# A change to a kernel

A Trainium2 kernel in raw Bass. Each change is traced through the code before it is run; then its result is given, and at the end why.

## The inputs

From the reference program:

~~~python
kernel_name = 'mk_conv_attn_hybrid_d2_conv_nchw512_r4_95f944'
~~~

The reference program's inputs, by name, type and shape:

~~~text
x: float32 [16, 128, 16, 16]
L0_conv_K_w: float32 [49, 128]
L0_conv_K_b: float32 [49]
L0_conv_conv0_w: float32 [128, 128]
L0_conv_conv0_b: float32 [128]
L0_conv_ln_w: float32 [128, 7, 7]
L0_conv_ln_b: float32 [128, 7, 7]
L0_conv_conv1_w: float32 [128, 128]
L0_conv_conv1_b: float32 [128]
L1_ffn_router_w: float32 [128, 8]
L1_ffn_router_b: float32 [8]
L1_ffn_w1: float32 [8, 128, 256]
L1_ffn_b1: float32 [8, 256]
L1_ffn_wg: float32 [8, 256, 256]
L1_ffn_bg: float32 [8, 256]
L1_ffn_wv: float32 [8, 256, 256]
L1_ffn_bv: float32 [8, 256]
L1_ffn_w2: float32 [8, 256, 128]
L1_ffn_b2: float32 [8, 128]
~~~

## The kernel

This version passes the check below. Parts that the changes do not touch are left out, as marked.

~~~python
from contextlib import ExitStack
import numpy as np
import concourse.bass as bass
from concourse import mybir
F32 = mybir.dt.float32
BF16 = mybir.dt.bfloat16
F32R = mybir.dt.float32r
U32 = mybir.dt.uint32
I32 = mybir.dt.int32
ALU = mybir.AluOpType
ACT = mybir.ActivationFunctionType
AX = mybir.AxisListType
P = 128
BATCH, C, SIDE_IN, TAPS = 16, 128, 16, 7
HW = SIDE_IN * SIDE_IN
# ... lines 16 to 18 left out
PAIRS = BATCH // 2
CHUNKS = HW // P
TILES = 2 * CHUNKS
PAIR_TOKENS = 2 * HW
TOKENS = BATCH * HW
EXPERTS, HID = 8, 256
# ... lines 25 to 33 left out
ROWS = EXPERTS * REGION + P
ROW = C + 4
SPLIT = 5
HALVES = ((0, SPLIT), (SPLIT, PAIRS))
# ... lines 38 to 41 left out
def constants():
    k = np.arange(P)
    ident = np.eye(P)
    group = (k[:, None] // GROUP == k[None, :] // GROUP) / GROUP
    mean = np.full((P, P), 1.0 / (C * KK))
    before = (k[:, None] < k[None, :]).astype(np.float64)
# ... lines 48 to 50 left out
    pos = np.arange(HW)
# ... lines 52 to 65 left out
    inv = np.zeros((P, 4, HW))
    inv[:WIDE, 0], inv[:WIDE, 1] = re[:, :WIDE].T, im[:, :WIDE].T
    inv[:BOTH, 2], inv[:BOTH, 3] = both(re, -re).T, both(im, im).T
    return {"ident": ident, "group": group, "mean": mean, "before": before,
            "fwd": fwd, "tapf": tapf, "inv": inv.reshape(P, -1)}
WIDTHS = {"ident": P, "group": P, "mean": P, "before": P, "fwd": CHUNKS * (2 * WIDE + BOTH),
          "tapf": 2 * WIDE + 2 * BOTH, "inv": 4 * HW}
STARTS = dict(zip(WIDTHS, np.cumsum([0] + list(WIDTHS.values())).tolist()))
CONST_COLS = sum(WIDTHS.values())
# ... lines 75 to 79 left out
def build(nc, a_in, out):
# ... lines 81 to 85 left out
    with ctx:
        rows_dram = [nc.dram_tensor(f"rows_dram{k}", (ROWS, ROW), F32, kind="Internal").ap() for k in range(2)]
        moe_dram = [nc.dram_tensor(f"moe_dram{k}", (2 * TOKENS, C), F32, kind="Internal").ap() for k in range(2)]
        const = sb("const", [P, CONST_COLS])
        def cst(name):
            return const[:, STARTS[name]:STARTS[name] + WIDTHS[name]]
        ident, group_avg, mean_all = cst("ident"), cst("group"), cst("mean")
# ... lines 93 to 98 left out
        before = sb("before", [P, P], BF16)
# ... lines 100 to 120 left out
        xt = sb("xt", [P, PAIRS, TILES, C])
# ... lines 122 to 135 left out
        kexp = sb("kexp", [P, HW])
        ktot = sb("ktot", [P, 1])
        krec = sb("krec", [P, 1])
        kprob = sb("kprob", [P, HW])
# ... lines 140 to 162 left out
        e_attn = sb("e_attn", [P, 2, CHUNKS, HW])
        asum = sb("asum", [P, 2, CHUNKS])
        arec = sb("arec", [P, 2, CHUNKS])
        t2 = sb("t2", [P, PAIRS, TILES, C])
# ... lines 167 to 173 left out
        iota8 = sb("iota8", [P, EXPERTS])
        dest = sb("dest", [P, PAIRS, TILES, 2], U32)
# ... lines 176 to 184 left out
        base = sb("base", [P, PAIRS + 2, EXPERTS])
# ... lines 186 to 189 left out
        banks = [ctx.enter_context(nc.psum_tensor(f"bank{i}", [P, 512], F32)) for i in range(8)]
        bank_k, bank_t, bank_b, bank_o, bank_s0, bank_s1, bank_d0, bank_d1 = banks
        bank_s = (bank_s0, bank_s1)
        bank_d = (bank_d0, bank_d1)
# ... lines 194 to 198 left out
        ld_bias = sem("ld_bias")
        ld_c1b, ld_router = sem("ld_c1b"), sem("ld_router")
        ld_w2, ld_b2 = sem("ld_w2"), sem("ld_b2")
        ld_bg = [sem("ld_bg0"), sem("ld_bg1")]
        router_sub, router_done = sem("router_sub"), sem("router_done")
        bgt_psum, bgt_done = sem("bgt_psum"), sem("bgt_done")
        const_ready = sem("const_ready")
        iota_ready = sem("iota_ready")
        gn_step = sem("gn_step")
        gn_mv_done, gn_avg, gn_e2_done = sem("gn_mv_done"), sem("gn_avg"), sem("gn_e2_done")
        gn_avg2, gn_var_done, gn_rstd_done, g_done = sem("gn_avg2"), sem("gn_var_done"), sem("gn_rstd_done"), sem("g_done")
        gn_bias_done = sem("gn_bias_done")
        wmul_psum, whigh_done, wlow_done = sem("wmul_psum"), sem("whigh_done"), sem("wlow_done")
        wdiff_done, wbias_done = sem("wdiff_done"), sem("wbias_done")
        keys_done, gt_psum, gt_done = sem("keys_done"), sem("gt_psum"), sem("gt_done")
        key_step = sem("key_step")
        kshift_done, kexp_done, krec_done, kprob_done = sem("kshift_done"), sem("kexp_done"), sem("krec_done"), sem("kprob_done")
        pt_psum, pt_done, fraw_psum, fraw_done = sem("pt_psum"), sem("pt_done"), sem("fraw_psum"), sem("fraw_done")
        conv0_psum, f0_done, fmean_psum, fcen_done = sem("conv0_psum"), sem("f0_done"), sem("fmean_psum"), sem("fcen_done")
        fsqs_done, fvar_psum, fvar_done, frstd_done = sem("fsqs_done"), sem("fvar_psum"), sem("fvar_done"), sem("frstd_done")
        flw_done, fln_done, frelu_done = sem("flw_done"), sem("fln_done"), sem("frelu_done")
        filt_psum, filt_done = sem("filt_psum"), sem("filt_done")
        ghat_psum, ghat_done = sem("ghat_psum"), sem("ghat_done")
        what_psum, zhat_done = sem("what_psum"), sem("zhat_done")
        prod_done = sem("prod_done")
        conv_psum, t1_done = sem("conv_psum"), sem("t1_done")
        ln_step = sem("ln_step")
        ln_var_done, ln_rstd_done = sem("ln_var_done"), sem("ln_rstd_done")
        z_done, zt_psum, qt_done = sem("z_done"), sem("zt_psum"), sem("qt_done")
        score_psum, e_done = sem("score_psum"), sem("e_done")
        arec_done, attn_psum, t2_done = sem("arec_done"), sem("attn_psum"), sem("t2_done")
        ln2_step = sem("ln2_step")
        ln2_var_done, ln2_rstd_done = sem("ln2_var_done"), sem("ln2_rstd_done")
        z2_done, row2_done, z2t_psum, z2t_done = sem("z2_done"), sem("row2_done"), sem("z2t_psum"), sem("z2t_done")
        logit_psum, logits_done = sem("logit_psum"), sem("logits_done")
        route_step = sem("route_step")
        lshift_done, lexp_done, either_done = sem("lshift_done"), sem("lexp_done"), sem("either_done")
        rank_psum, base_done, pos_done, row_done = sem("rank_psum"), sem("base_done"), sem("pos_done"), sem("row_done")
        sent = [sem("sent0"), sem("sent1")]
        STAGES = 7
        rounds = PAIRS + STAGES - 3
        LAST = PAIRS - 1
# ... lines 241 to 247 stand in the diff
        def stages(i):
            return [p if 0 <= p < PAIRS else None for p in range(i, i - STAGES, -1)]
        def through(i, stage):
            return min(max(i - stage + 1, 0), PAIRS)
        N, A, B, D, E = 0, 1, 2, 4, 5
        CC = 3
        expert_rounds = list(range(1, EXPERTS + 1))
        def experts_through(i):
            return sum(r <= i for r in expert_rounds)
        def expert_in(i):
            return experts_through(i) - 1 if i in expert_rounds else None
        def after(eng, semaphore, count):
            if count > 0:
                eng.wait_ge(semaphore, count)
        with nc.Block() as block:
            @block.sync
            def _(sp):
                def load_x(p):
                    sp.dma_start(xc[:, p % 2, :].rearrange("c (b n) -> c b n", b=2),
                                 a_in["x"][2 * p:2 * p + 2].rearrange("b c n -> c b n")).then_inc(ld_x[p % 2], 16)
                def load_w(e):
                    sp.dma_start(wgv[:, e % 2, :, 0:HID],
                                 a_in["wg"][e].rearrange("(h p) f -> p h f", p=P)).then_inc(ld_w[e % 2], 16)
                    sp.dma_start(wgv[:, e % 2, :, HID:2 * HID],
                                 a_in["wv"][e].rearrange("(h p) f -> p h f", p=P)).then_inc(ld_w[e % 2], 16)
                    sp.dma_start(w1t[:, e % 2, :, :],
                                 a_in["w1t"][e].rearrange("(h p) d -> p h d", p=P)).then_inc(ld_w[e % 2], 16)
                load_x(0)
                sp.dma_start(const[:, 0:STARTS["fwd"]], a_in["const"][:, 0:STARTS["fwd"]]).then_inc(ld_c1, 16)
                sp.dma_start(small[:, :], a_in["small"]).then_inc(ld_c1, 16)
                load_x(1)
                load_w(0)
                sp.dma_start(const[:, STARTS["fwd"]:CONST_COLS], a_in["const"][:, STARTS["fwd"]:CONST_COLS]).then_inc(ld_c2, 16)
                load_w(1)
                def load_bg(e):
                    sp.dma_start(bg_row[0:1, e % 2, :].rearrange("o (r f) -> o r f", f=P),
                                 bgt[4 * e:4 * e + 4, :]).then_inc(ld_bg[e % 2], 16)
                sp.wait_ge(bgt_done, 1)
                load_bg(0)
                load_bg(1)
                def reload_w(x):
                    sp.wait_ge(wmul_psum, x - 1)
# ... lines 290 to 292 left out
                for p in range(2, PAIRS):
                    sp.wait_ge(g_done, p - 1)
# ... lines 295 to 297 left out
                    if p < 2 + PAIRS // 2:
# ... lines 299 to 304 left out
            def _(pool):
# ... lines 306 to 308 left out
                pool.iota(iota8[:, :], pattern=[[1, EXPERTS]], base=0, channel_multiplier=0,
                          allow_small_or_imprecise_dtypes=True).then_inc(iota_ready, 1)
                for k in (0, SPLIT + 1):
                    pool.iota(base[:, k, :], pattern=[[REGION, EXPERTS]], base=0, channel_multiplier=0,
                              allow_small_or_imprecise_dtypes=True).then_inc(iota_ready, 1)
                pool.iota(dest[:, :, :, :], pattern=[[TILES, PAIRS], [1, TILES], [TOKENS, 2]],
                          base=0, channel_multiplier=PAIRS * TILES).then_inc(iota_ready, 1)
                pool.wait_ge(iota_ready, 5)
                experts["constants"](pool)
                def dispatch(f, tiles):
                    for t in tiles:
                        for k in range(2):
                            pool.indirect_dma_start(
                                rows_dram[f >= SPLIT], bass.IndirectOffsetOnAxis(ap=slot[:, f % 2, 2 * t + k:2 * t + k + 1], axis=0),
                                row[:, f % 2, t, k, :], None).then_inc(sent[f % 2], 16)
                for i in range(rounds):
# ... lines 325 to 332 left out
                    if n is not None:
                        pool.wait_ge(gn_var_done, n + 1)
                        after(pool, g_done, n - 1)
                        pool.tensor_tensor(gn_rstd[:, n % 2, :], gn_var[:, :], minus_half[:, 0:2], ALU.pow).then_inc(gn_rstd_done, 1)
                    if c is not None:
                        pool.wait_ge(ln_var_done, c + 1)
                        after(pool, z_done, c)
# ... lines 340 to 344 left out
                    if d is not None:
                        pool.wait_ge(ln2_var_done, d + 1)
                        after(pool, z2_done, d)
                        pool.tensor_tensor(ln2_rstd[:, :], ln2_var[:, :], minus_half[:, :], ALU.pow).then_inc(ln2_rstd_done, 1)
                dispatch(LAST - 1, range(1, TILES))
                def last_dispatch(t):
                    pool.wait_ge(row_done, PAIRS)
                    pool.wait_ge(row2_done, PAIRS)
                    dispatch(LAST, range(t, t + 1))
                experts["gpsimd"](pool, last_dispatch)
            @block.scalar
            def _(act):
# ... lines 357 to 362 left out
                def router_input(e):
                    act.wait_ge(z2t_psum, e + 1)
                    after(act, logit_psum, e)
                    act.activation(z2t[:, :], bank_t[:, :], ACT.Copy).then_inc(z2t_done, 1)
# ... lines 367 to 373 left out
                for i in range(rounds):
                    n, a, b, c, d, e, _ = stages(i)
                    x = expert_in(i)
                    if a is not None:
# ... lines 378 to 380 left out
                        act.activation(gt[:, a % 2, :, :].rearrange("p h c -> p (h c)"), bank_t[:, :], ACT.Copy).then_inc(gt_done, 1)
# ... lines 382 to 384 left out
                    if b is not None:
# ... lines 386 to 388 left out
                        for s in range(2):
                            last = act.activation(f0[:, s, :], bank_b[:, s * KK:(s + 1) * KK], ACT.Identity, bias=c0_b,
                                                  accum_out=fsum[:, s:s + 1])
                        last.then_inc(f0_done, 1)
                    if d is not None:
                        act.wait_ge(zt_psum, d + 1)
                        after(act, score_psum, 2 * d)
                        act.activation(qt[:, :], bank_t[:, :], ACT.Tanh).then_inc(qt_done, 1)
# ... lines 397 to 409 left out
                    if a is not None:
                        act.wait_ge(kshift_done, a + 1)
                        after(act, kprob_done, a)
                        act.activation(kexp[:, :], bank_k[:, 0:HW], ACT.Exp, bias=kshift[:, 0:1], accum_out=ktot[:, 0:1]).then_inc(kexp_done, 1)
# ... lines 414 to 420 left out
                    if d is not None:
                        after(act, attn_psum, d)
                        after(act, arec_done, d)
                        for s in range(2):
                            act.wait_ge(score_psum, 2 * d + s + 1)
                            for h in range(CHUNKS):
                                act.activation(e_attn[:, s, h, :], bank_s[s][:, h * HW:(h + 1) * HW], ACT.Exp,
# ... lines 428 to 433 left out
                    if a is not None:
                        act.wait_ge(pt_psum, a + 1)
                        after(act, fraw_psum, a)
                        act.activation(pt[:, :, :].rearrange("p h k -> p (h k)"), bank_k[:, HW:2 * HW], ACT.Copy).then_inc(pt_done, 1)
# ... lines 438 to 440 left out
                    if a is not None:
                        act.wait_ge(fraw_psum, a + 1)
                        after(act, conv0_psum, a - 1)
                        act.activation(fraw[:, a % 2, :, :], bank_k[:, 0:2 * KKP].rearrange("p (s k) -> p s k", s=2)[:, :, 0:KK],
# ... lines 445 to 448 left out
                    if n is not None:
# ... lines 450 to 452 left out
                        for s in range(2):
                            last = act.activation(gbuf[:, n % 2, s * HW:(s + 1) * HW], xc[:, n % 2, s * HW:(s + 1) * HW], ACT.Identity,
                                                  scale=gn_rstd[:, n % 2, s:s + 1], bias=gn_bias[:, n % 2, s:s + 1])
                        last.then_inc(g_done, 1)
                experts["scalar"](act, lambda: router_input(LAST), lambda: second_row(LAST), lambda: weights_exp(LAST))
            @block.vector
            def _(dve):
# ... lines 460 to 500 left out
                def rest_products(c):
                    dve.wait_ge(ghat_done, 2 * c + 2)
                    dve.wait_ge(what_psum, 2 * c + 2)
                    dve.tensor_tensor(zhat[0:BOTH, 2:4, :], bank_d1[0:BOTH, :].rearrange("p (r c) -> p r c", r=2),
                                      spread(ghat[0:BOTH, c % 2, 2, :], 1, 2), ALU.mult).then_inc(zhat_done, 1)
                def rows_of(e):
# ... lines 507 to 512 left out
                    last.then_inc(z2_done, 1)
                def logits_of(e):
                    source = bank_t if e == LAST else bank_b
# ... lines 516 to 529 left out
                def chosen_of(e):
                    dve.wait_ge(route_step, 7 * e + 2)
                    for t in range(TILES):
                        last = dve.tensor_tensor(chosen[:, t, :, :], spread(iota8[:, :], 1, 2),
# ... lines 534 to 547 left out
                def positions_of(e):
                    source = bank_t if e == LAST else bank_b
                    dve.wait_ge(rank_psum, e + 1)
                    after(dve, base_done, e)
                    dve.tensor_tensor(base[:, base_at(e) + 1, :], base[:, base_at(e), :], source[:, 96:96 + EXPERTS], ALU.add).then_inc(base_done, 1)
                    dve.tensor_tensor(pos[:, :, :], source[:, 64:96].rearrange("p (t e) -> p t e", t=TILES),
                                      spread(base[:, base_at(e), :], 1, TILES), ALU.add).then_inc(pos_done, 1)
# ... lines 555 to 565 left out
                def last_pair(j):
                    if j == 2:
                        rows_of(LAST)
                    if j == 10:
                        logits_of(LAST)
                    if j == 11:
                        best_of(LAST)
                    if j == 12:
                        best_index_of(LAST)
                    if j == 13:
                        chosen_of(LAST)
                    if j == 14:
                        either_of(LAST)
                    if j == 16:
                        exp_sum_of(LAST)
                    if j == 17:
                        exp_reciprocal_of(LAST)
                    if j == 18:
                        weights_of(LAST)
                    if j == 19:
                        positions_of(LAST)
                    if j == 20:
                        chosen_positions_of(LAST)
                    if j == 21:
                        slots_of(LAST)
                    if j == 22:
                        slot_indices_of(LAST)
# ... lines 593 to 600 left out
                for i in range(rounds):
                    n, a, b, c, d, e, _ = stages(i)
# ... lines 603 to 605 left out
                        dve.tensor_copy(before[:, :], cst("before")).then_inc(const_ready, 1)
# ... lines 607 to 611 left out
                    if b is not None:
                        dve.wait_ge(fmean_psum, b + 1)
                        after(dve, fsqs_done, b)
                        dve.tensor_tensor(fcen[:, :, :], f0[:, :, :], spread(bank_b[:, 128:130], 2, KK), ALU.subtract).then_inc(fcen_done, 1)
                    if a is not None:
                        dve.wait_ge(keys_done, a + 1)
                        dve.reduce_max(kmax[:, :], bank_k[:, 0:HW], AX.X).then_inc(key_step, 1)
                    if e is not None:
                        rows_of(e)
                        if e == LAST - 1:
# ... lines 622 to 642 left out
                    if n is not None:
                        dve.wait_ge(ld_x[n % 2], 16 * (n // 2 + 1))
                        for s in range(2):
                            last = dve.bn_stats(gn_raw[:, n % 2, s, :], xc[:, n % 2, s * HW:(s + 1) * HW])
# ... lines 647 to 661 left out
                    if b is not None:
                        dve.wait_ge(fvar_psum, b + 1)
                        dve.tensor_scalar(fvar[:, :], bank_b[:, 132:134], EPS, None, ALU.add).then_inc(fvar_done, 1)
# ... lines 665 to 671 left out
                    if n is not None:
                        dve.wait_ge(gn_avg, n + 1)
                        dve.tensor_tensor(gn_dev[:, :], gn_mv[:, n % 2, :, 0], bank_d1[:, 0:2], ALU.subtract).then_inc(gn_step, 1)
                        dve.tensor_copy(gn_mean[:, n % 2, :], bank_d1[:, 0:2])
# ... lines 676 to 693 left out
                    if c is not None:
# ... lines 695 to 697 left out
                        dve.tensor_tensor(t1[:, c % 2, :, :].rearrange("p t c -> p (t c)"), bank_o[:, :],
# ... lines 699 to 701 left out
                    if n is not None:
                        dve.wait_ge(gn_avg2, n + 1)
                        dve.tensor_scalar(gn_var[:, :], bank_d1[:, 4:6], EPS, None, ALU.add).then_inc(gn_var_done, 1)
# ... lines 705 to 709 left out
                    if n is not None:
                        dve.wait_ge(gn_rstd_done, n + 1)
                        after(dve, g_done, n - 1)
# ... lines 713 to 715 left out
                        dve.wait_ge(e_done, 4 * (d + 1))
                        dve.reciprocal(arec[:, :, :], asum[:, :, :]).then_inc(arec_done, 1)
                    if e is not None:
                        slots_of(e)
                    if b is not None:
                        if b == 0:
                            dve.wait_ge(ld_c1b, 16)
                        dve.wait_ge(filt_psum, b + 1)
                        after(dve, what_psum, 2 * b)
                        dve.tensor_tensor(filt[:, :, :], bank_b[0:KK, 256:512].rearrange("k (s c) -> k s c", s=2),
                                          spread(c1_b[:, :], 1, 2), ALU.add).then_inc(filt_done, 1)
                    if e is not None:
                        slot_indices_of(e)
                    if c is not None:
                        dve.wait_ge(ln_rstd_done, c + 1)
                        after(dve, attn_psum, c - 1)
                        for t in range(TILES):
                            last = dve.tensor_scalar(z[:, c % 2, t, :], t1[:, c % 2, t, :], ln_mv[:, t, 0:1], ln_rstd[:, t:t + 1],
                                                     ALU.subtract, ALU.mult)
                        last.then_inc(z_done, 1)
                    if d is not None:
                        dve.wait_ge(arec_done, d + 1)
                        dve.wait_ge(attn_psum, d + 1)
                        for t in range(TILES):
                            h, s = divmod(t, 2)
                            last = dve.scalar_tensor_tensor(t2[:, d, t, :], bank_o[:, t * C:(t + 1) * C], arec[:, s, h:h + 1],
                                                            t1[:, d % 2, t, :], ALU.mult, ALU.add)
                        last.then_inc(t2_done, 1)
                        dve.wait_ge(t2_done, d + 1)
                        layer_norm_stats(t2[:, d], ln2_raw, ln2_mv, ln2_var, ln2_step, ln2_var_done, d)
                    if e == SPLIT - 1:
                        experts["tables"](dve, 0)
                    if x is not None and a is None:
                        weight_bias(x)
                        low_part(x)
                    if i == 0:
                        dve.wait_ge(bgt_psum, 1)
                        dve.tensor_copy(bgt[:, :], bank_b[0:EXPERTS * 4, 0:P]).then_inc(bgt_done, 1)
                    if expert_in(i + 1) is not None:
                        weight_differences(expert_in(i + 1))
                experts["vector"](dve, last_pair)
# ... lines 757 to 762 stand in the diff
                            last = pe.matmul(bank_s[r // 2][0:tile_rows[r], r % 2 * 2 * C:(r % 2 + 1) * 2 * C],
                                             fwd[:, h, tile_cols[r]], gt[:, b % 2, h, :],
# ... lines 765 to 773 stand in the diff
                def router(i, e):
# ... lines 775 to 784 stand in the diff
                def ranks(i, e):
                    bank = bank_t if e == LAST else bank_b
                    if e == 0:
                        pe.wait_ge(const_ready, 1)
                    pe.wait_ge(either_done, e + 1)
                    after(pe, fvar_done, through(i, B))
                    place = bank[:, 64:64 + (TILES + 1) * EXPERTS].rearrange("p (t e) -> p t e", e=EXPERTS)
                    pe.matmul(place, before[:, :], either[:, :, :], start=True, stop=False)
                    for u in range(TILES):
                        last = pe.matmul(place[:, u + 1:, :], ones[:, :], spread(either[:, u, :], 1, TILES - u),
                                         start=False, stop=(u == TILES - 1))
                    last.then_inc(rank_psum, 1)
                def attention(i, d):
                    pe.wait_ge(e_done, 4 * (d + 1))
                    after(pe, t1_done, through(i, CC))
                    after(pe, t2_done, d)
                    for h in range(CHUNKS):
                        for s in range(2):
                            for k in range(CHUNKS):
                                last = pe.matmul(bank_o[:, (h * 2 + s) * C:(h * 2 + s + 1) * C], e_attn[:, s, k, h * P:(h + 1) * P],
# ... lines 805 to 814 stand in the diff
                    last.then_inc(zt_psum, 1)
                def expert_weights(i, x):
                    pe.wait_ge(wdiff_done, x + 1)
                    after(pe, prod_done, through(i, CC))
                    after(pe, wlow_done, x)
                    for h in range(2):
                        last = pe.matmul(bank_d0[:, :], w1d[:, h, :], wgv[:, x % 2, h, :], start=(h == 0), stop=(h == 1))
                    last.then_inc(wmul_psum, 1)
                for i in range(rounds):
# ... lines 824 to 833 stand in the diff
                                                    gbuf[:, a % 2, s * HW + h * P:s * HW + (h + 1) * P], ident)
                        last.then_inc(gt_psum, 1)
                        after(pe, fraw_done, a)
                        for s in range(2):
                            last = pe.matmul(bank_k[s * KKP:(s + 1) * KKP, 0:HW], kw_t, gbuf[:, a % 2, s * HW:(s + 1) * HW], start=True, stop=True)
                        last.then_inc(keys_done, 1)
                    if x is not None and b is None and a is not None:
                        expert_weights(i, x)
                    if b is not None:
                        pe.wait_ge(fraw_done, b + 1)
                        after(pe, filt_done, b)
                        after(pe, pos_done, through(i - 1, E))
                        pe.matmul(bank_b[:, 0:2 * KK], c0_t, fraw[:, b % 2, :, :].rearrange("p s k -> p (s k)"), start=True, stop=True).then_inc(conv0_psum, 1)
                    if c is not None:
                        pe.wait_ge(filt_done, c + 1)
                        if c == 0:
                            pe.wait_ge(ld_c2, 16)
                        after(pe, prod_done, c)
                        after(pe, zhat_done, 2 * c)
                        after(pe, wlow_done, experts_through(i - 1))
                        for r in range(4):
                            last = pe.matmul(bank_d[r // 2][0:tile_rows[r], r % 2 * 2 * C:(r % 2 + 1) * 2 * C],
                                             tapf[0:KK, tile_cols[r]], filt[:, :, :].rearrange("k s c -> k (s c)"),
                                             start=True, stop=True)
                            if r % 2:
                                last.then_inc(what_psum, 1)
# ... lines 860 to 865 stand in the diff
                        if b == 0:
                            pe.wait_ge(ld_c2, 16)
                        after(pe, ghat_done, 2 * b)
                        after(pe, e_done, 4 * through(i - 1, D))
                        features_spectrum(b, (0, 1))
                    if b is not None:
                        features_spectrum(b, (2,))
                    if d is not None and b is None:
                        features_of_z(i, d)
# ... lines 875 to 883 stand in the diff
                                                 qt[:, s * HW:(s + 1) * HW], start=True, stop=True)
                            last.then_inc(score_psum, 1)
                    if e is not None and b is None:
                        router_input(i, e)
                        router(i, e)
# ... lines 889 to 900 stand in the diff
                        last.then_inc(pt_psum, 1)
                    if n is not None:
                        pe.wait_ge(gn_mv_done, n + 1)
                        after(pe, zhat_done, 2 * through(i, CC))
                        pe.matmul(bank_d1[:, 0:2], group_avg, gn_mv[:, n % 2, :, 0], start=True, stop=True).then_inc(gn_avg, 1)
                    if c is not None:
                        pe.wait_ge(zhat_done, 2 * (c + 1))
                        after(pe, t2_done, through(i - 1, D))
                        after(pe, t1_done, c)
                        for h in range(CHUNKS):
                            for r in range(4):
                                last = pe.matmul(bank_o[:, h * 2 * C:(h + 1) * 2 * C], inv[0:tile_rows[r], r, h * P:(h + 1) * P],
                                                 zhat[0:tile_rows[r], r, :], start=(r == 0), stop=(r == 3))
                        last.then_inc(conv_psum, 1)
                    if d is not None and c is None:
                        attention(i, d)
# ... lines 917 to 922 stand in the diff
                        pe.wait_ge(pt_done, a + 1)
                        pe.wait_ge(gt_done, a + 1)
                        for s in range(2):
                            for h in range(CHUNKS):
                                last = pe.matmul(bank_k[:, s * KKP:(s + 1) * KKP], gt[:, a % 2, h, s * C:(s + 1) * C],
                                                 pt[:, h, s * KKP:(s + 1) * KKP], start=(h == 0), stop=(h == CHUNKS - 1))
                        last.then_inc(fraw_psum, 1)
                    if d is not None and c is not None:
                        attention(i, d)
                    if b is not None:
                        pe.wait_ge(frelu_done, b + 1)
                        after(pe, pos_done, through(i, E))
                        for s in range(2):
                            last = pe.matmul(bank_b[0:KK, 256 + s * C:256 + (s + 1) * C], frelu[:, s, :], c1_t, start=True, stop=True)
                        last.then_inc(filt_psum, 1)
                    if x is not None and a is None:
                        expert_weights(i, x)
                    if i == 0:
                        pe.wait_ge(ld_bias, 32)
                        pe.transpose(bank_b[0:EXPERTS * 4, 0:P], bgv[:, :], ident).then_inc(bgt_psum, 1)
                    if i == 1:
                        pe.wait_ge(bgt_done, 1)
                    if i == rounds - 2:
                        experts["table_columns"](pe, 0)
                def last_pair(j):
                    if j == 5:
                        router_input(rounds, LAST)
                    if j == 8:
                        router(rounds, LAST)
                    if j == 17:
                        ranks(rounds, LAST)
                    if j == 28:
                        experts["table_columns"](pe, 1)
# ... lines 956 to 961 stand in the diff
    A = COUNTS[0]
    NTHR = SPLIT * PAIR_TOKENS // P
    ZERO = EXPERTS * REGION
    region = sb("region", [P, E])
    threshold = sb("threshold", [P, NTHR])
    channel = sb("channel", [P, 1])
    channel_rows = sb("channel_rows", [P, 1])
    iota9 = sb("iota9", [P, E + 1])
    count = sb("count", [P, E])
    more = sb("more", [P, E, NTHR])
    nblk = sb("nblk", [P, E])
    upto = sb("upto", [P, E, E])
    cumt = sb("cumt", [P, E, E])
    cum = sb("cum", [P, E])
    cum_before = sb("cum_before", [P, E])
    offset = sb("offset", [P, E + 1])
    past = sb("past", [P, E])
    expert = sb("expert", [P, 1])
    offs = sb("offs", [P, E + 1])
    start = sb("start", [P, 1])
    block_row = sb("block_row", [P, 1])
    block_expert = sb("block_expert", [P, 1])
    table = sb("table", [1, 2, 2, P], I32)
    pad_at = sb("pad_at", [1, 2, E], I32)
    pad_row = sb("pad_row", [P, ROW])
    warm = sb("warm", [P, 1])
    xs = sb("xs", [P, U, ROW])
    x_high = sb("x_high", [P, 2, P], F32R)
    x_low = sb("x_low", [P, 2, P], F32R)
    silu = sb("silu", [P, 2, HID])
    gated = sb("gated", [P, 2, HID])
    gatedt = sb("gatedt", [P, 2, HID])
    ys = sb("ys", [P, U, C])
    in_wgv = g["wgv"].rearrange("p a b f -> p (a b f)").rearrange("p (b t c) -> p b t c", t=TILES, c=C)
    in_z, in_exp = g["z"], g["e_attn"].rearrange("p s h n -> p s (h n)").rearrange("p s (t c) -> p s t c", c=C)
    y_second = [in_wgv[:, 0], in_wgv[:, 1], in_wgv[:, 2], in_wgv[:, 3], in_z[:, 0], in_z[:, 1], in_exp[:, 0], in_exp[:, 1]]
    bank_k, bank_t, bank_b, bank_o, bank_s0, bank_s1, bank_d0, bank_d1 = banks
    bank_x, bank_h, bank_g, bank_y = (bank_k, bank_d0), (bank_s0, bank_s1), bank_o, (bank_b, bank_d1)
    names = ("consts triangle pads_sent zeros_sent pad_at_ready chain "
             "block_ready table_psum table_ready "
             "xt_psum xhigh_done xlow_done h_psum silu_done gated_done gt_psum gt_done y_psum ys_done "
             "sum1_done sum_done stored").split()
    S = {n: sem("moe_" + n) for n in names}
    xs_loaded = [sem(f"moe_xs_loaded{u}") for u in range(U)]
    ys_sent = [sem(f"moe_ys_sent{u}") for u in range(U)]
    y_loaded = [sem(f"moe_y_loaded{p}") for p in range(PAIRS)]
# ... lines 1008 to 1011 left out
    def constants_(pool):
        pool.memset(pad_row[:, :], 0.0)
        pool.iota(region[:, :], pattern=[[REGION, E]], base=0, channel_multiplier=0, allow_small_or_imprecise_dtypes=True)
        pool.iota(threshold[:, :], pattern=[[P, NTHR]], base=0, channel_multiplier=0, allow_small_or_imprecise_dtypes=True)
        pool.iota(channel[:, :], pattern=[[0, 1]], base=0, channel_multiplier=1, allow_small_or_imprecise_dtypes=True)
        pool.iota(channel_rows[:, :], pattern=[[0, 1]], base=0, channel_multiplier=P, allow_small_or_imprecise_dtypes=True)
        pool.iota(iota9[:, :], pattern=[[1, E + 1]], base=0, channel_multiplier=0, allow_small_or_imprecise_dtypes=True)
        pool.iota(offset[:, E:E + 1], pattern=[[0, 1]], base=ZERO, channel_multiplier=-P,
                  allow_small_or_imprecise_dtypes=True).then_inc(S["consts"], 1)
        pool.wait_ge(S["consts"], 1)
        pool.iota(pad_row[:, C + 1:C + 2].bitcast(U32), pattern=[[0, 1]], base=SKIP, channel_multiplier=1).then_inc(S["consts"], 1)
        pool.wait_ge(S["consts"], 2)
        for k in range(2):
            pool.dma_start(rows_dram[k][ZERO:ZERO + P, :], pad_row[:, :]).then_inc(S["zeros_sent"], 16)
    def gpsimd(pool, last_dispatch):
        for j in range(NB):
            u = j % U
            pool.wait_ge(S["ys_done"], j + 1)
            pool.indirect_dma_start(moe_dram[half_of(j)], bass.IndirectOffsetOnAxis(ap=xs[:, u, C + 1:C + 2].bitcast(U32), axis=0),
# ... lines 1031 to 1034 left out
    def load_result(queue, p, k):
        halves = moe_dram[p >= SPLIT].rearrange("(k n p t) c -> k n p (t c)", k=2, n=P, t=TILES)
        into = y_second[p] if k else y_first[:, p, :, :]
        queue.dma_start(into.rearrange("n t c -> n (t c)"), halves[k, :, p]).then_inc(y_loaded[p], 16)
    def all_sent(queue, count):
        for u in range(U):
            queue.wait_ge(ys_sent[u], 16 * len(range(u, count, U)))
# ... lines 1042 to 1044 left out
    def sync(sp):
        def write_pads(k, some):
            sp.wait_ge(S["pad_at_ready"], k + 1)
            sp.wait_ge(S["consts"], 2)
            for e in some:
                row0 = sp.value_load(pad_at[0:1, k, e:e + 1], min_val=0, max_val=ZERO)
                sp.dma_start(rows_dram[k][bass.ds(row0, P), :], pad_row[:, :]).then_inc(S["pads_sent"], 16)
# ... lines 1052 to 1058 left out
        for j in range(NB):
# ... lines 1060 to 1068 left out
            sp.dma_start(xs[:, u, :], rows_dram[half_of(j)][bass.ds(row0, P), :]).then_inc(xs_loaded[u], 16)
# ... lines 1070 to 1078 left out
        for p in range(SPLIT, PAIRS):
            load_result(sp, p, 0)
        for p in range(SPLIT, PAIRS):
            store(sp, p)
        sp.wait_ge(S["stored"], 16 * PAIRS)
    def scalar(act, transposed_rows, second_row, weights_exp):
# ... lines 1085 to 1091 left out
        for j in range(NB):
# ... lines 1093 to 1095 left out
            act.activation(silu[:, j % 2, :], bank_h[j % 2][:, 0:HID], ACT.Silu).then_inc(S["silu_done"], 1)
# ... lines 1097 to 1106 left out
        for p in range(SPLIT, PAIRS):
            load_result(act, p, 1)
    def triangle(dve):
        dve.wait_ge(g["iota_ready"], 5)
        dve.tensor_tensor(upto[:, :, :], spread(iota8[:, :], 2, E), spread(iota8[:, :], 1, E), ALU.is_ge).then_inc(S["triangle"], 1)
    def tables(dve, k, part=None):
        n = [9 * k + 3 * (part or 0)]
        final = base[:, SPLIT if k == 0 else PAIRS + 1, :]
# ... lines 1115 to 1118 left out
        if part in (None, 0):
# ... lines 1120 to 1123 left out
            then(dve.tensor_tensor(count[:, :], final, region[:, :], ALU.subtract))
            then(dve.tensor_tensor(more[:, :, :], spread(count[:, :], 2, NTHR), spread(threshold[:, :], 1, E), ALU.is_gt))
# ... lines 1126 to 1138 left out
    def table_columns(pe, k):
        bank = bank_t if k else bank_k
        pe.wait_ge(S["block_ready"], k + 1)
        if k == 0:
            pe.wait_ge(g["keys_free"], PAIRS)
        else:
            pe.wait_ge(g["rank_free"], PAIRS)
        pe.transpose(bank[0:1, 0:P], block_row[:, :], ident)
        pe.transpose(bank[0:1, P:2 * P], block_expert[:, :], ident).then_inc(S["table_psum"], 1)
    def table_copy(dve, k):
        bank = bank_t if k else bank_k
        dve.wait_ge(S["table_psum"], k + 1)
        dve.tensor_copy(table[:, k, :, :].rearrange("o r j -> o (r j)"), bank[0:1, 0:2 * P]).then_inc(S["table_ready"], 1)
    def vector(dve, last_pair):
# ... lines 1153 to 1165 left out
        def first_sum(p):
            dve.wait_ge(y_loaded[p], 16 * 2)
            dve.tensor_tensor(t2[:, p, :, :], t2[:, p, :, :], y_first[:, p, :, :], ALU.add).then_inc(S["sum1_done"], 1)
        def second_sum(p):
            dve.wait_ge(S["sum1_done"], p + 1)
            dve.tensor_tensor(y_second[p], t2[:, p, :, :], y_second[p], ALU.add).then_inc(S["sum_done"], 1)
        low_part(0)
        for j in range(NB):
            if j < NB - 1:
                low_part(j + 1)
            dve.wait_ge(S["silu_done"], j + 1)
            dve.scalar_tensor_tensor(gated[:, j % 2, :], bank_h[j % 2][:, HID:2 * HID], xs[:, j % U, C:C + 1], silu[:, j % 2, :],
                                     ALU.mult, ALU.mult).then_inc(S["gated_done"], 1)
            if j >= 2:
                scale(j - 2)
            last_pair(j)
            p, k = divmod(j - (NB - 2 * SPLIT - 4), 2)
            if 0 <= p < SPLIT:
                if k == 0:
                    first_sum(p)
                else:
                    second_sum(p)
        scale(NB - 2)
        scale(NB - 1)
        for p in range(SPLIT, PAIRS):
            first_sum(p)
            second_sum(p)
    def tensor(pe, last_pair):
        pe.wait_ge(g["wlow_done"], E)
        pe.wait_ge(g["ld_w2"], 16)
        pe.wait_ge(S["table_ready"], 1)
        def expert_of(j):
            return pe.value_load(table[0:1, half_of(j), 1, entry(j):entry(j) + 1], min_val=0, max_val=E - 1)
        def x_transpose(j):
            if j == 1:
                pe.wait_ge(g["conv_free"], 2 * PAIRS)
            pe.wait_ge(xs_loaded[j % U], 16 * (j // U + 1))
            pe.transpose(bank_x[j % 2][:, 0:P], xs[:, j % U, 0:C], ident).then_inc(S["xt_psum"], 1)
        def hidden_high(j, e):
            if j == 0:
                pe.wait_ge(g["gt_free"], 4 * PAIRS)
            pe.wait_ge(S["xhigh_done"], j + 1)
# ... lines 1208 to 1213 stand in the diff
            if j == 0:
                pe.wait_ge(g["attn_free"], PAIRS)
            pe.wait_ge(S["gated_done"], j + 1)
            if j > 0:
                pe.wait_ge(S["gt_done"], j)
            for h in range(2):
                last = pe.transpose(bank_g[:, h * P:(h + 1) * P], gated[:, j % 2, h * P:(h + 1) * P], ident)
            last.then_inc(S["gt_psum"], 1)
        def down(j, e):
            if j == 0:
                pe.wait_ge(g["rank_free"], PAIRS - 1)
            pe.wait_ge(S["gt_done"], j + 1)
            if j >= 2:
                pe.wait_ge(S["ys_done"], j - 1)
            for h in range(2):
                last = pe.matmul(bank_y[j % 2][:, 0:C], gatedt[:, j % 2, h * P:(h + 1) * P], w2_all[:, bass.ds(e * (2 * C) + h * C, C)],
                                 start=(h == 0), stop=(h == 1))
            last.then_inc(S["y_psum"], 1)
        known = {0: expert_of(0)}
        x_transpose(0)
        for j in range(NB):
            if j < NB - 1:
                x_transpose(j + 1)
            hidden_high(j, known[j])
            if j < NB - 1:
                known[j + 1] = expert_of(j + 1)
            hidden_low(j, known[j])
            if j > 0:
                gated_transpose(j - 1)
            if j > 1:
                down(j - 2, known[j - 2])
            last_pair(j)
        gated_transpose(NB - 1)
        down(NB - 2, known[NB - 2])
        down(NB - 1, known[NB - 1])
    return {"constants": constants_, "gpsimd": gpsimd, "sync": sync, "scalar": scalar, "triangle": triangle,
            "tables": tables, "table": table_copy, "table_columns": table_columns, "vector": vector, "tensor": tensor}
def kernel(**inputs):
    import concourse.bacc as bacc
    from concourse.bass_utils import run_bass_kernel_spmd
    f = {k: np.asarray(v) for k, v in inputs.items()}
    x = f["x"].reshape(BATCH, C, HW)
# ... lines 1256 to 1266 left out
    const = constants()
    arrays = {
        "x": x,
        "xt": x.reshape(PAIRS, 2, C, CHUNKS, P).transpose(4, 0, 3, 1, 2).reshape(P, PAIRS, TILES, C),
        "const": np.concatenate([const[n] for n in WIDTHS], 1).astype(np.float32),
# ... lines 1272 to 1285 left out
    out = nc.dram_tensor("out", (P, PAIRS, TILES, C), F32, kind="ExternalOutput").ap()
    build(nc, aps, out)
    got = run_bass_kernel_spmd(nc, [{"in_" + k: v for k, v in arrays.items()}], core_ids=[0]).results[0]["out"]
    got = got.reshape(P, PAIRS, CHUNKS, 2, C).transpose(1, 3, 4, 2, 0)
    return got.reshape(BATCH, C, SIDE_IN, SIDE_IN)
~~~

## The check

Each version is built for the chip and then run in the instruction-level simulator with its race detector on. The run must end, and the outputs must be finite and agree with the reference within bounds. A version can fail by a data race, a semaphore race, a deadlock, NaN or inf, wrong values, a read of memory that it has not written, or a refusal by the build. The simulator fills memory that was never written with NaN and refuses most reads of bytes that still belong to an earlier tile. The race detector takes semaphore waits and drains, with what follows from them, as order. Queue order serves between TensorE's matmuls and transposes, except in the row-tile case below; on another engine it does not order a compute instruction's write after an earlier compute instruction's read, whatever the distance. It also counts as data races, when nothing orders them, two engines on one PSUM bank and 32-partition quadrant, reads included; two matmuls from different row tiles of one tiling mode into one bank and quadrant; and two Pool instructions in which different Q7 cores both read or both write the same 16 partitions, the cores being counted from each operand's start partition. A wait on an engine's compute instruction covers its earlier compute instructions. Most reads of SBUF or PSUM bytes last written under another tensor's name are refused, padding included.

## Change 1, to the kernel above

~~~diff
--- before.py
+++ after.py
@@ -241,7 +241,7 @@
         def base_at(e):
             return e if e < SPLIT else e + 1
         experts = expert_programs(sb, sem, out, dict(
-            rows_dram=rows_dram, moe_dram=moe_dram, ident=ident, iota8=iota8, base=base,
+            rows_dram=rows_dram, moe_dram=moe_dram, ident=ident, ident_mean=const[:, 0:2 * P], iota8=iota8, base=base,
             b2_all=b2_all, w_high=w_high, w_low=w_low, w2_all=w2_all, t2=t2, first=xt, banks=banks, sent=sent, ld_w2=ld_w2, ld_b2=ld_b2,
             minus_half=minus_half, base_done=base_done, iota_ready=iota_ready, wlow_done=wlow_done, z2t_done=z2t_done,
             wgv=wgv, z=z, e_attn=e_attn, gt_free=e_done, conv_free=zhat_done, attn_free=t2_done, rank_free=pos_done, keys_free=fraw_done))
@@ -757,6 +757,9 @@
             @block.tensor
             def _(pe):
                 pe.wait_ge(ld_c1, 32)
+                def keep_busy(bank, count):
+                    for _ in range(count):
+                        pe.matmul(bank, ident, const[:, 0:2 * P], start=True, stop=True)
                 def features_spectrum(b, tiles):
                     for r in tiles:
                         for h in range(CHUNKS):
@@ -765,9 +768,11 @@
                                              start=(h == 0), stop=(h == CHUNKS - 1))
                     last.then_inc(ghat_psum, 1)
                 def router_input(i, e):
-                    pe.wait_ge(z2_done, e + 1)
                     after(pe, gt_done, through(i, A))
                     after(pe, qt_done, through(i, D))
+                    if e >= PAIRS - 3 and e < LAST:
+                        keep_busy(bank_t[:, 0:2 * P], 3)
+                    pe.wait_ge(z2_done, e + 1)
                     for t in range(TILES):
                         last = pe.transpose(bank_t[:, t * P:(t + 1) * P], row[:, e % 2, t, 0, 0:C], ident)
                     last.then_inc(z2t_psum, 1)
@@ -775,10 +780,12 @@
                     bank = bank_t if e == LAST else bank_b
                     if e == 0:
                         pe.wait_ge(router_done, 1)
-                    pe.wait_ge(z2t_done, e + 1)
                     after(pe, fcen_done, through(i, B))
                     after(pe, filt_done, through(i - 1, B))
                     after(pe, pos_done, e)
+                    if e >= PAIRS - 3 and e < LAST:
+                        keep_busy(bank[:, 2 * P:4 * P], 2)
+                    pe.wait_ge(z2t_done, e + 1)
                     for t in range(TILES):
                         last = pe.matmul(bank[:, t * EXPERTS:(t + 1) * EXPERTS], z2t[:, t * P:(t + 1) * P], router_d[:, :], start=True, stop=True)
                     last.then_inc(logit_psum, 1)
@@ -805,10 +812,12 @@
                                                  z[:, d % 2, k * 2 + s, :], start=(k == 0), stop=(k == CHUNKS - 1))
                     last.then_inc(attn_psum, 1)
                 def features_of_z(i, d):
-                    pe.wait_ge(z_done, d + 1)
                     after(pe, gt_done, through(i, A))
                     after(pe, z2t_done, through(i - 1, E))
                     after(pe, qt_done, d)
+                    if d == LAST:
+                        keep_busy(bank_t[:, 0:2 * P], 8)
+                    pe.wait_ge(z_done, d + 1)
                     for t in range(TILES):
                         h, s = divmod(t, 2)
                         last = pe.transpose(bank_t[:, s * HW + h * P:s * HW + (h + 1) * P], z[:, d % 2, t, :], ident)
@@ -824,10 +833,12 @@
                     n, a, b, c, d, e, _ = stages(i)
                     x = expert_in(i)
                     if a is not None:
-                        pe.wait_ge(g_done, a + 1)
                         after(pe, gt_done, a)
                         after(pe, qt_done, through(i - 1, D))
                         after(pe, z2t_done, through(i - 1, E))
+                        if a < 4:
+                            keep_busy(bank_t[:, 0:2 * P], (12, 4, 2, 6)[a])
+                        pe.wait_ge(g_done, a + 1)
                         for h in range(CHUNKS):
                             for s in range(2):
                                 last = pe.transpose(bank_t[:, h * 2 * C + s * C:h * 2 * C + (s + 1) * C],
@@ -860,6 +871,8 @@
                     if d is not None and b is not None:
                         features_of_z(i, d)
                     if b is not None:
+                        if b == 0:
+                            keep_busy(bank_o[:, 0:2 * P], 2)
                         pe.wait_ge(f0_done, b + 1)
                         pe.matmul(bank_b[:, 128:130], mean_all, fsum[:, :], start=True, stop=True).then_inc(fmean_psum, 1)
                         pe.wait_ge(gt_done, b + 1)
@@ -875,9 +888,11 @@
                     if e is not None and b is not None:
                         router_input(i, e)
                     if d is not None:
-                        pe.wait_ge(qt_done, d + 1)
                         after(pe, ghat_done, 2 * through(i, B))
                         after(pe, e_done, 4 * d)
+                        if b is None:
+                            keep_busy(bank_s[0][:, 0:2 * P], 2)
+                        pe.wait_ge(qt_done, d + 1)
                         for s in range(2):
                             for h in range(CHUNKS):
                                 last = pe.matmul(bank_s[s][:, h * HW:(h + 1) * HW], qt[:, s * HW + h * P:s * HW + (h + 1) * P],
@@ -889,12 +904,16 @@
                     if e is not None and b is not None:
                         router(i, e)
                     if b is not None:
+                        if b < 2:
+                            keep_busy(bank_o[:, 0:2 * P], 3)
                         pe.wait_ge(fsqs_done, b + 1)
                         after(pe, logits_done, through(i, E))
                         pe.matmul(bank_b[:, 132:134], mean_all, fsqs[:, :], start=True, stop=True).then_inc(fvar_psum, 1)
                     if x is not None and b is not None and a is not None:
                         expert_weights(i, x)
                     if a is not None:
+                        if a == 0:
+                            keep_busy(bank_o[:, 0:2 * P], 9)
                         pe.wait_ge(kprob_done, a + 1)
                         for h in range(CHUNKS):
                             last = pe.transpose(bank_k[:, HW + h * P:HW + (h + 1) * P], kprob[:, h * P:(h + 1) * P], ident)
@@ -917,6 +936,8 @@
                     if e is not None:
                         ranks(i, e)
                     if n is not None:
+                        if c is None:
+                            keep_busy(bank_o[:, 0:2 * P], (2, 2, 8)[i])
                         pe.wait_ge(gn_e2_done, n + 1)
                         pe.matmul(bank_d1[:, 4:6], group_avg, gn_e2[:, :], start=True, stop=True).then_inc(gn_avg2, 1)
                     if a is not None:
@@ -956,6 +977,7 @@
                 experts["tensor"](pe, last_pair)
 def expert_programs(sb, sem, out, g):
     rows_dram, moe_dram, ident, banks = g["rows_dram"], g["moe_dram"], g["ident"], g["banks"]
+    ident_mean = g["ident_mean"]
     iota8, base, w_high, w_low, w2_all, t2, y_first = g["iota8"], g["base"], g["w_high"], g["w_low"], g["w2_all"], g["t2"], g["first"]
     b2_all = g["b2_all"]
     E, NB, U = EXPERTS, BLOCKS, RING
@@ -1208,6 +1230,9 @@
             pe.matmul(bank_h[j % 2][:, :], x_high[:, j % 2, :], w_high[:, bass.ds(e * (2 * HID), 2 * HID)], start=True, stop=False)
             pe.matmul(bank_h[j % 2][:, :], x_high[:, j % 2, :], w_low[:, bass.ds(e * (2 * HID), 2 * HID)], start=False, stop=False)
         def hidden_low(j, e):
+            if j == 0:
+                for _ in range(8):
+                    pe.matmul(bank_h[1][:, 0:2 * P], ident, ident_mean, start=True, stop=True)
             pe.wait_ge(S["xlow_done"], j + 1)
             pe.matmul(bank_h[j % 2][:, :], x_low[:, j % 2, :], w_high[:, bass.ds(e * (2 * HID), 2 * HID)], start=False, stop=True).then_inc(S["h_psum"], 1)
         def gated_transpose(j):
~~~

### Trace

1. The hunks in order.
- `ident_mean=const[:, 0:2 * P]` joins the dict given to `expert_programs`.
- `keep_busy(bank, count)` is new: `count` matmuls of `ident` with `const[:, 0:2 * P]` (K = 128, M = 128, N = 256), start and stop both True, with no semaphore.
- `router_input`: the `z2_done` wait moves last; 3 dummies go into `bank_t[:, 0:256]` for e = 5, 6.
- `router`: the `z2t_done` wait moves last; 2 dummies go into `bank[:, 256:512]` for e = 5, 6.
- `features_of_z`: the `z_done` wait moves last; 8 dummies go into `bank_t` for d = 7.
- The a block: the `g_done` wait moves last; 12, 4, 2, 6 dummies go into `bank_t` for a = 0..3.
- `bank_o` dummies: b == 0 (2), b < 2 (3), a == 0 (9), and n with c None, `(2, 2, 8)[i]`.
- Scores: the `qt_done` wait moves last; 2 dummies go into `bank_s[0]` when b is None.
- `hidden_low`, j == 0: 8 dummies go into `bank_h[1]`, with `ident_mean` bound above.

2. Operands and names. `STARTS` gives ident 0, group 128, mean 256, before 384, fwd 512, so columns 0:256 are ident and group. They arrive with the DMA of `const[:, 0:STARTS["fwd"]]`, and the block opens with `pe.wait_ge(ld_c1, 32)`, the full count of the two transfers on `ld_c1`. Both operands are F32 in SBUF. The output is 256 fp32, 1 KiB, inside one 2 KiB bank. Plain fp32 matmuls are legal, and `group_avg` with `gn_mv` is of the same kind. `ident_mean` is bound from `g` before the nested `tensor` runs, and `const` exists when the dict is made. The values are finite, so no NaN comes from here.

3. Do the moved waits change the possible progress? Each moved wait sits among waits of the same engine with only dummies between, and the dummies wait for nothing. The set that must hold before the real instruction is the same, and no other engine waits on a dummy. No cycle arises.

4. What the move can expose is a dummy that starts before an access that only the moved wait had covered. So each bank needs its readers listed.

5. The a block, `bank_t`. a = i - 1, so a = 0..3 fall in rounds 1..4. Printed readers of `bank_t`: ACT's copy to `gt` (`gt_done`), Tanh to `qt` (`qt_done`), the copy to `z2t` (`z2t_done`), and readers for LAST and for the second table (k = 1) only.
- a = 0: nothing was written to the bank earlier.
- a = 3, i = 4: `after(pe, gt_done, a)` waits for 3, which covers pairs 0..2. `through(3, D)` = 0 and `through(3, E)` = 0; d = 0 is only issued later in round 4.

Every earlier reader is covered without `g_done`. The real transposes follow on PE, where the Trainium skill's PSUM page says that writes land in issue order; `gt_psum` is attached to the last of them, so ACT reads after the dummies too.

6. `features_of_z`, d = 7, i = 11. b is None, so the call is the one under `b is None`. Waits: `gt_done` through(11, A) = 8, `z2t_done` through(10, E) = 6, `qt_done` 7. The last earlier users of `bank_t` are z2t of e = 5 (count 6) and zt of d = 6 (count 7). All are read before a dummy writes.

7. `router_input`, e = 5 at i = 10 and e = 6 at i = 11. Could z2t of e - 1 still be read? This function does not wait for it, but `features_of_z` ran just before in the same round with `z2t_done` through(i - 1, E) = 5 or 6, which equals e. zt of this round is covered by `qt_done` through(i, D) = 7 or 8. So `z2_done` was not carrying the order. LAST = 7 arrives through `last_pair`, where `e < LAST` is false.

8. `router`, e = 5, 6, `bank_b[:, 256:512]`. This bank holds several things, so the whole bank matters, not just those columns.
- conv0 columns: ACT writes `f0`, and PE itself waited for `f0_done` 8 in round 9.
- fmean: `fcen_done` through(10, B) = 8.
- fvar and filt: `filt_done` through(9, B) = min(8, 8) = 8. That add comes later on DVE than the fvar read, and a wait on an engine's compute instruction covers its earlier compute instructions.
- logits and ranks of e - 1: `pos_done` e. `positions_of` reads the ranks for base first and pos second, and pos carries the increment.
- DVE reads logits before the ranks, on the same engine. Whether ACT's softmax reads the bank is in left-out lines; in any case its result is needed for the weights, and in the printed `last_pair` order that precedes positions.

There is no b in rounds 10 and 11, so no filter data is lost. `start=True` clears bits over the bank, but no group is open: `ranks` opens and closes its own group in one run and comes afterwards. For e = 5, 6 the bank is `bank_b`, not `bank_t`.

9. `bank_o`. In the rounds its writers are conv (c) and `attention` (d); DVE reads it for `t1` and `t2`. The dummies:
- n with c None: i = 0, 1, 2, so the tuple index stays within 3; for i = 11, where c is None again, n is None.
- a == 0: round 1.
- b == 0: round 2.
- b < 2: rounds 2 and 3.

Only round 3 is delicate: b = 1 and c = 0. The dummies stand in the fvar block, and conv for c = 0 is issued after the gn_avg block, further down the same round. So nothing of `bank_o` has been read or holds results yet. Conv then overwrites with `start=(r == 0)`, and its first matmul in the bank clears the bits.

10. Conv itself has two accumulation groups in that bank, for h = 0 and h = 1, run one after the other. A dummy never lands between them.

11. Scores, `bank_s[0]`, d = 6 at i = 10 and d = 7 at i = 11 (b is None also at i < 2, but d is None there). Waits before the dummies: `ghat_done` 16 and `e_done` 4d = 24 or 28. ACT's Exp makes four increments per d, so 4d covers every earlier score read, and 16 covers the eight spectra at two per pair. The body of the ghat reader is left out. Scores follow in queue order and overwrite columns 0:256 with start=True.

12. `hidden_low`, j = 0. The group for j = 0 is open in `bank_h[0]` = `bank_s0` after `hidden_high`, with its last term still to come. Would the dummy clear its bits? It writes `bank_h[1]` = `bank_s1`, another 2 KiB bank; the skill's PSUM page puts the zero region at one bank, so the sum survives. Readers of `bank_s1`: `hidden_high` waited for `gt_free` = `e_done` at 32, all of Exp, and `ghat_done` 16 was waited for earlier on PE. Silu for j = 1 reads later, after `h_psum` 2, and `hidden_high(1)` restarts the bank.

13. Row tiles: the dummies use K = 128 from partition 0, the whole array, so they are no row tile of a split mode. No semaphore gains an increment, so counts are unchanged.

14. Weighing: no fault found. The riskiest access is the `bank_b` dummy in `router` before `z2t_done`; `after(pe, pos_done, e)` and `after(pe, filt_done, through(i - 1, B))` close it. Residual doubt lies in readers hidden in left-out lines. The forecast is a pass.

Verdict before the run: it passes the check (chance of passing: 90 in 100).

### Result

The version passed the check. It also gave the right result on a Trainium2 chip.

## Why change 1 passed

A near version failed with a data race:

~~~text
PsumBankConflict: PSUM bank conflict (core 0): DVE READ(bank7) and the earlier PE WRITE(bank7) both use PSUM bank 7, partitions 0-31, and nothing orders them: the earlier instruction is PE instruction #3 and engine DVE is only synchronized with PE instructions through #1.
Prior Instruction I-6129 :  PE Matmult out=[dt.float32@bank7_set+256:[[512, 128], [1, 256]]] in=[dt.float32@const_set:[[2758, 128], [1, 256]], dt.float32@const_set:[[2758, 128], [1, 128]]] start_tensor_calc=True stop_tensor_calc=True tile_size=(128, 128) tile_position=(0, 0) 
[cut]
~~~

From that version to this one:

~~~diff
--- before.py
+++ after.py
@@ -873,5 +873,5 @@
                     if b is not None:
                         if b == 0:
-                            keep_busy(bank_b[:, 2 * P:4 * P], 2)
+                            keep_busy(bank_o[:, 0:2 * P], 2)
                         pe.wait_ge(f0_done, b + 1)
                         pe.matmul(bank_b[:, 128:130], mean_all, fsum[:, :], start=True, stop=True).then_inc(fmean_psum, 1)
@@ -906,5 +906,5 @@
                     if b is not None:
                         if b < 2:
-                            keep_busy(bank_b[:, 2 * P:4 * P], 3)
+                            keep_busy(bank_o[:, 0:2 * P], 3)
                         pe.wait_ge(fsqs_done, b + 1)
                         after(pe, logits_done, through(i, E))
@@ -914,5 +914,5 @@
                     if a is not None:
                         if a == 0:
-                            keep_busy(bank_k[:, HW:HW + 2 * P], 9)
+                            keep_busy(bank_o[:, 0:2 * P], 9)
                         pe.wait_ge(kprob_done, a + 1)
                         for h in range(CHUNKS):
@@ -938,5 +938,5 @@
                     if n is not None:
                         if c is None:
-                            keep_busy(bank_d1[:, 2 * P:4 * P], (2, 2, 8)[i])
+                            keep_busy(bank_o[:, 0:2 * P], (2, 2, 8)[i])
                         pe.wait_ge(gn_e2_done, n + 1)
                         pe.matmul(bank_d1[:, 4:6], group_avg, gn_e2[:, :], start=True, stop=True).then_inc(gn_avg2, 1)
~~~

The weak point is where dummies are issued before a wait while another engine may still be reading a PSUM bank. The last of the four altered places shows it. DVE waits for `gn_avg` and then reads `bank_d1[:, 0:2]` into `gn_dev` and `gn_mean`. PE issues the next dummies before `pe.wait_ge(gn_e2_done, n + 1)`, so nothing orders them with that read.

The near version put them in `bank_d1[:, 2 * P:4 * P]`. `bank_d1` is bank 7, and the message reports a DVE read of bank 7 against a PE matmul at `bank7_set+256`. It names no DVE line, so the `gn_avg` reads are the likely partner. Other columns do not help: the PSUM page and the message both go by bank and 32-partition quadrant.

`keep_busy(bank_o[:, 0:2 * P], (2, 2, 8)[i])` keeps it right. With `if c is None` and n present, it runs in rounds 0, 1 and 2. The other `bank_o` dummies run in rounds 1, 2 and 3. The first printed use of `bank_o` is conv for c = 0 in round 3, issued on PE after them, and DVE reads it only after that. The near version's dummies in `bank_b` and `bank_k` also stood before waits that cover other reads of those banks: ACT's for `f0` and `kexp`, and DVE's for `fcen` and `kmax`; that they would conflict is likely, not run.

The trace in hindsight. Step 9 decided it: it dates every `bank_o` dummy to rounds 0 to 3 and places the delicate round 3 before conv. Its numbers recount correctly. Step 14 ranked another access as riskiest, while the near version's run points at the bank chosen in step 9's places; that is a ranking, and step 9 had already closed them. Steps 8, 11 and 12 leaned on left-out lines: ACT's softmax reads, the body of the ghat reader, and the wait ahead of Silu. The pass settles those doubts for the simulator, and the separate chip run gave the right result.

To carry over. When filler matmuls are moved ahead of a wait, list which engines may still be reading the target bank at that point, in the whole bank and not only the columns written, and date the bank's first real use round by round.
